# A change to a kernel

A Trainium2 kernel in Tile for eight cores. Each change is traced through the code before it is run; then its result is given, and at the end why.

## The inputs

From the reference program:

~~~python
kernel_name = 'mk_cond_seq_d1_seqx_r2_8215a7'
~~~

The reference program's inputs, by name, type and shape, before any split over the cores:

~~~text
x: bfloat16 [4, 1024, 512]
cond_1024: bfloat16 [4, 512]
L0_cond_g1: bfloat16 [1]
L0_cond_g2: bfloat16 [1]
L0_cond_gq: bfloat16 [1]
L0_cond_gk: bfloat16 [1]
L0_cond_Wqkv: bfloat16 [1536, 512]
L0_cond_bqkv: bfloat16 [1536]
L0_cond_Wproj: bfloat16 [512, 512]
L0_cond_bproj: bfloat16 [512]
L0_cond_Wfc1: bfloat16 [2048, 512]
L0_cond_bfc1: bfloat16 [2048]
L0_cond_Wfc2: bfloat16 [512, 2048]
L0_cond_bfc2: bfloat16 [512]
L0_cond_Wada: bfloat16 [3072, 512]
L0_cond_bada: bfloat16 [3072]
~~~

## The kernel

This version passes the check below.

~~~python
from contextlib import ExitStack
import concourse.bass as bass
import concourse.tile as tile
from concourse import mybir
from concourse.libnrt import (
    get_dma_mask_from_physical,
    logical_to_physical_core_id,
    PhysicalAddress,
)
from concourse.masks import make_identity
BF = mybir.dt.bfloat16
F32 = mybir.dt.float32
AF = mybir.ActivationFunctionType
ALU = mybir.AluOpType
I32 = mybir.dt.int32
ET = mybir.EngineType
D = 512
HD = 32
DM = 2048
T = 1024
CH = 256
NCH = 2
GROUPS = [list(range(8))]
def input_shard_spec() -> dict[str, tuple]:
    eight = ("core_a", "core_b", "hbm")
    return {"L0_cond_Wfc1": (eight, None), "L0_cond_Wfc2": (None, eight)}
def _bits(mask):
    return bin(mask).count("1")
def kernel(tc: tile.TileContext, ins: dict, outs: list) -> None:
    nc = tc.nc
    out = outs[0]
    x = ins["x"]
    cond = ins["cond_1024"]
    W = {k[len("L0_cond_"):]: v for k, v in ins.items() if k.startswith("L0_cond_")}
    pid = nc.partition_id()
    hh = pid % 2
    bb = pid // 2
    consts = tc.sbuf_pool(name="consts", bufs=1)
    sb = tc.sbuf_pool(name="sb", bufs=2)
    ps_sc = tc.psum_pool(name="ps_sc", bufs=2)
    ps_av = tc.psum_pool(name="ps_av", bufs=1)
    ps_m = tc.psum_pool(name="ps_m", bufs=2)
    with consts as cp, sb as sp, ps_sc as psc, ps_av as pav, ps_m as pm, nc.allow_low_precision(
        reason="bf16 storage"
    ):
        out_own = cp.tile([128, 4, D], BF, name="out_own")
        out_all = cp.tile([128, 8, 4, D], BF, name="out_all")
        w1T = cp.tile([128, 8, 4, 256], BF, name="w1T")
        w2T = cp.tile([128, 8, 2, D], BF, name="w2T")
        o_recv = [cp.tile([128, 2, CH], BF, name=f"o_recv{c}") for c in range(NCH)]
        o_send = [cp.tile([128, 2, CH], BF, name=f"o_send{c}") for c in range(NCH)]
        _body(tc, nc, locals())
def _body(tc, nc, env):
    g = dict(env)
    (cp, sp, psc, pav, pm) = (g["cp"], g["sp"], g["psc"], g["pav"], g["pm"])
    x, cond, W, out = g["x"], g["cond"], g["W"], g["out"]
    pid, hh, bb = g["pid"], g["hh"], g["bb"]
    w1T, w2T, o_recv, o_send, out_own, out_all = (
        g["w1T"], g["w2T"], g["o_recv"], g["o_send"], g["out_own"], g["out_all"])
    stack = ExitStack()
    stack2 = ExitStack()
    cc = stack.enter_context(tc.collective(
        replica_groups=GROUPS, shared_outs=[w1T[:], w2T[:]] + [t[:] for t in o_recv],
        sems=2 + NCH))
    w_sem, ex_sem = cc.sems[:2], cc.sems[2:2 + NCH]
    warm = cp.tile([128, 8], F32, name="warm")
    nc.vector.memset(warm[:], 0.0)
    nc.scalar.activation(warm[:], warm[:], AF.Tanh)
    c_b = cp.tile([128, D], BF, name="c_b")
    nc.sync.dma_start(out=c_b[:], in_=cond[bass.ds(bb, 1), :].broadcast_to([128, D]))
    vec = cp.tile([128, 128], BF, name="vec")
    nc.vector.memset(vec[:], 0.0)
    gsc = cp.tile([1, 4], BF, name="gsc")
    xv = x.rearrange("b (h t) d -> (b h) t d", h=2)
    xn = [cp.tile([128, 4, D], BF, name=f"xn{i}") for i in range(2)]
    for i in range(2):
        nc.sync.dma_start(
            out=xn[0][:, 2 * i:2 * i + 2, :],
            in_=xv[bass.ds(pid, 1), 256 * i:256 * i + 256].rearrange("o (n p) d -> p (o n) d", p=128))
    wada = [cp.tile([128, 8, D], BF, name="wada0"), cp.tile([128, 16, D], BF, name="wada1")]
    wadv = W["Wada"].rearrange("(t p) d -> p t d", p=128)
    nc.scalar.dma_start(out=wada[0][:, 4:8, :], in_=wadv[:, 4:8, :])
    nc.scalar.dma_start(out=wada[0][:, 0:4, :], in_=wadv[:, 0:4, :])
    nc.sync.dma_start(
        out=xn[1][:],
        in_=xv[bass.ds(bb * 2 + 1 - hh, 1)].rearrange("o (n p) d -> p (o n) d", p=128))
    wq = cp.tile([128, 6, D], BF, name="wq")
    wqv = W["Wqkv"].rearrange("(s h t p) d -> s h p t d", s=3, h=2, p=128)
    R_BADA, R_BQ, R_BPROJ, R_B1, R_B2 = 16, 40, 44, 48, 64
    rowsv = lambda a: a.rearrange("(t p) -> t p", p=128)
    bqv = W["bqkv"].rearrange("(s h t p) -> s h t p", s=3, h=2, p=128)
    ident = cp.tile([128, 128], BF, name="ident")
    make_identity(nc, ident[:])
    nc.gpsimd.dma_start(out=vec[R_BADA:R_BADA + 24, :], in_=rowsv(W["bada"]))
    for i, k in enumerate(("g1", "g2", "gq", "gk")):
        nc.gpsimd.dma_start(out=gsc[0:1, i:i + 1], in_=W[k].rearrange("(o a) -> o a", o=1))
    nc.gpsimd.dma_start(out=vec[R_BPROJ:R_BPROJ + 4, :], in_=rowsv(W["bproj"]))
    nc.gpsimd.dma_start(out=vec[R_B1:R_B1 + 16, :], in_=rowsv(W["bfc1"]))
    nc.gpsimd.dma_start(out=vec[R_B2:R_B2 + 4, :], in_=rowsv(W["bfc2"]))
    for s in range(2):
        nc.scalar.dma_start(
            out=vec[R_BQ + 2 * s:R_BQ + 2 * s + 2, :],
            in_=bqv[s][bass.ds(hh, 1)].rearrange("o t p -> (o t) p"))
    for s in (1, 0, 2):
        nc.sync.dma_start(
            out=wq[:, 2 * s:2 * s + 2, :],
            in_=wqv[s][bass.ds(hh, 1)].rearrange("o p t d -> p (o t) d"))
    bv_b = cp.tile([128, 256], BF, name="bv_b")
    nc.scalar.dma_start(
        out=bv_b[:],
        in_=bqv[2][bass.ds(hh, 1)].rearrange("o t p -> o (t p)").broadcast_to([128, 256]))
    w1n = cp.tile([128, 2, D], BF, name="w1n")
    w2n = cp.tile([128, 4, 256], BF, name="w2n")
    nc.sync.dma_start(out=w1n[:], in_=W["Wfc1"].rearrange("(t p) d -> p t d", p=128))
    nc.sync.dma_start(out=w2n[:], in_=W["Wfc2"].rearrange("(t p) f -> p t f", p=128))
    nc.sync.dma_start(out=wada[1][:], in_=wadv[:, 8:24, :])
    wpn = cp.tile([128, 4, D], BF, name="wpn")
    wpv = W["Wproj"].rearrange("(t p) (h i) -> h p t i", p=128, h=2)
    nc.sync.dma_start(
        out=wpn[:, :, 0:256], in_=wpv[bass.ds(hh, 1)].rearrange("o p t i -> p (o t) i"))
    nc.sync.dma_start(
        out=wpn[:, :, 256:512], in_=wpv[bass.ds(1 - hh, 1)].rearrange("o p t i -> p (o t) i"))
    ones = cp.tile([128, 128], BF, name="ones")
    nc.vector.memset(ones[:], 1.0)
    blk = cp.tile([128, 4], BF, name="blk")
    nc.vector.memset(blk[:], 0.0)
    for r in range(4):
        nc.vector.memset(blk[32 * r:32 * r + 32, r:r + 1], 1.0)
    mhalf = cp.tile([128, 64], F32, name="mhalf")
    nc.vector.memset(mhalf[:], -0.5)
    wz = cp.tile([128, 512], BF, name="wz")
    nc.vector.memset(wz[:], 0.0)
    wps = pav.tile([128, 512], F32, name="wps", tag="po")
    for i in range(44):
        nc.tensor.matmul(wps[:], wz[:, 0:128], wz[:], start=True, stop=True)
    def big_ps(name, shape, dt):
        return psc.tile(shape, dt, name=name, tag="sc")
    def mis_ps(name, shape, dt):
        return pm.tile(shape, dt, name=name, tag="m")
    sil = cp.tile([128, D], F32, name="sil")
    nc.scalar.activation(sil[:], c_b[:], AF.Tanh, scale=0.5)
    nc.scalar.preload_act_table(AF.Sqrt)
    nc.vector.tensor_scalar(sil[:], sil[:], 0.5, 0.5, ALU.mult, ALU.add)
    nc.vector.tensor_tensor(sil[:], sil[:], c_b[:], ALU.mult)
    ada = cp.tile([128, 24], F32, name="ada")
    def ada_rows(js):
        for j in js:
            jk = sp.tile([128, D], BF, name="jk")
            w = wada[0][:, j, :] if j < 8 else wada[1][:, j - 8, :]
            nc.vector.scalar_tensor_tensor(
                jk[:], w, 1.0, sil[:], ALU.mult, ALU.mult, accum_out=ada[:, j:j + 1])
    ssx = cp.tile([128, 8], F32, name="ssx")
    rsx = cp.tile([128, 8], F32, name="rsx")
    dg = cp.tile([128, 8, 128], BF, name="dg")
    for h in range(2):
        sl = slice(4 * h, 4 * h + 4)
        for i in range(4 * h, 4 * h + 4):
            junk = sp.tile([128, D], BF, name="junk")
            nc.scalar.activation(
                junk[:], xn[i // 4][:, i % 4, :], AF.Square, accum_out=ssx[:, i:i + 1])
        nc.scalar.activation(rsx[:, sl], ssx[:, sl], AF.Sqrt)
        nc.vector.tensor_scalar(rsx[:, sl], rsx[:, sl], 1e-12, None, ALU.max)
        nc.vector.reciprocal(rsx[:, sl], rsx[:, sl])
        for i in range(4 * h, 4 * h + 4):
            nc.vector.tensor_scalar(dg[:, i, :], ident[:], rsx[:, i:i + 1], None, ALU.mult)
    pv = mis_ps("pv", [128, 128], BF)
    nc.tensor.transpose(pv[:], vec[:], ident[:])
    vT = cp.tile([128, 128], F32, name="vT")
    nc.vector.tensor_copy(vT[:], pv[:])
    pg = mis_ps("pg", [128, 4], F32)
    nc.tensor.matmul(pg[:], ones[0:1, :], gsc[0:1, :], start=True, stop=True)
    gS = cp.tile([128, 4], F32, name="gS")
    nc.vector.tensor_copy(gS[:], pg[:])
    c_k = cp.tile([128, 1], F32, name="c_k")
    nc.vector.tensor_scalar(
        c_k[:], gS[:, 2:3], gS[:, 3:4], float(HD) ** 0.5, ALU.mult, ALU.mult)
    rD = float(D) ** 0.5
    sc1 = cp.tile([128, 4], F32, name="sc1")
    sc2 = cp.tile([128, 4], F32, name="sc2")
    def scales(s_t, off, gi):
        nc.vector.tensor_scalar(s_t[:], ada[:, off:off + 4], 1.0, rD, ALU.add, ALU.mult)
        nc.vector.tensor_scalar(s_t[:], s_t[:], gS[:, gi:gi + 1], None, ALU.mult)
    ada_rows((4, 5, 6, 7, 0, 1, 2, 3))
    nc.vector.tensor_tensor(ada[:, 0:8], ada[:, 0:8], vT[:, R_BADA:R_BADA + 8], ALU.add)
    scales(sc1, 4, 0)
    sh1 = ada[:, 0:4]
    wqT = cp.tile([128, 4, 768], BF, name="wqT")
    for dt in range(4):
        pt = mis_ps("pt_wq", [128, 768], BF)
        for j in (2, 3, 0, 1, 4, 5):
            nc.tensor.transpose(
                pt[:, 128 * j:128 * j + 128], wq[:, j, dt * 128:dt * 128 + 128], ident[:])
        if dt % 2 == 0:
            nc.vector.tensor_copy(wqT[:, dt, :], pt[:])
        else:
            nc.scalar.copy(wqT[:, dt, :], pt[:])
    hT = cp.tile([128, 4, T], BF, name="hT")
    for h in range(2):
        for d2 in range(2):
            pt = big_ps("pt_h", [128, 2, 512], F32)
            for e in range(2):
                dt = 2 * d2 + e
                for i in range(4):
                    nc.tensor.matmul(
                        pt[:, e, i * 128:i * 128 + 128], xn[h][:, i, dt * 128:dt * 128 + 128],
                        dg[:, 4 * h + i, :], start=True, stop=True)
                if dt % 2 == 0:
                    nc.vector.tensor_scalar(
                        hT[:, dt, h * 512:h * 512 + 512], pt[:, e], sc1[:, dt:dt + 1],
                        sh1[:, dt:dt + 1], ALU.mult, ALU.add)
                else:
                    nc.scalar.activation(
                        hT[:, dt, h * 512:h * 512 + 512], pt[:, e], AF.Identity,
                        bias=sh1[:, dt:dt + 1], scale=sc1[:, dt:dt + 1])
    qkT = {}
    raw = {}
    sqs = {}
    pool_ins = []
    rnbs = {}
    v_sb = cp.tile([128, 8, 256], BF, name="v_sb")
    def rsqrt(dst, src, w):
        t = sp.tile([128, 64], F32, name="nt")[:, 0:w]
        nc.vector.tensor_scalar(
            t.bitcast(I32), src.bitcast(I32), 1, None, ALU.logical_shift_right)
        nc.vector.tensor_scalar(
            dst.bitcast(I32), t.bitcast(I32), -1, 0x5F3759DF, ALU.mult, ALU.add)
        for _ in range(3):
            nc.vector.tensor_tensor(t, dst, dst, ALU.mult)
            nc.vector.scalar_tensor_tensor(t, t, -0.5, src, ALU.mult, ALU.mult)
            nc.vector.scalar_tensor_tensor(dst, t, 1.5, dst, ALU.add, ALU.mult)
    def qk_mm(gr, s, h, mk):
        if h == 0:
            raw[s, gr] = cp.tile([128, T], BF, name=f"raw{s}{gr}", tag=f"raw{s}")
        pq = mk("pq", [128, 512], F32)
        for dt in range(4):
            nc.tensor.matmul(
                pq[:], wqT[:, dt, 256 * s + 128 * gr:256 * s + 128 * gr + 128],
                hT[:, dt, h * 512:h * 512 + 512], start=dt == 0, stop=dt == 3)
        bcol = vT[:, R_BQ + 2 * s + gr:R_BQ + 2 * s + gr + 1]
        sq = sp.tile([128, 512], BF, name="sq", bufs=4)
        rsl = raw[s, gr][:, h * 512:h * 512 + 512]
        if gr == 0:
            nc.scalar.activation(sq[:], pq[:], AF.Square, bias=bcol)
        nc.vector.tensor_scalar(rsl, pq[:], bcol, None, ALU.add)
        if gr == 1:
            pool_ins.append(nc.gpsimd.tensor_tensor(sq[:], rsl, rsl, ALU.mult))
        sqs[s, gr, h] = sq
    def qk_ss(gr):
        pss = mis_ps("pss", [128, 2, 8, 4], F32)
        for s in (1, 0):
            for i in range(8):
                nc.tensor.matmul(
                    pss[:, s, i, :], sqs[s, gr, i // 4][:, (i % 4) * 128:(i % 4) * 128 + 128],
                    blk[:], start=True, stop=True)
        ssq = cp.tile([128, 64], F32, name="ssq", tag="ssq")
        rn = cp.tile([128, 64], F32, name="rn", tag="rn")
        pssf = pss[:].rearrange("p s a b -> p (s a b)")
        if gr == 0:
            nc.scalar.activation(rn[:], pssf, AF.Sqrt)
            nc.vector.tensor_scalar(rn[:], rn[:], 1e-12, None, ALU.max)
            nc.vector.reciprocal(rn[:], rn[:])
        else:
            nc.vector.tensor_scalar(ssq[:], pssf, 1e-24, None, ALU.max)
            rsqrt(rn[:], ssq[:], 64)
        rnb = cp.tile([128, 2, 8, 4, HD], BF, name=f"rnb{gr}", tag="rnb")
        for s in (1, 0):
            dst = rnb[:, s].rearrange("p a b e -> p (a b) e")
            src = rn[:, 32 * s:32 * s + 32].unsqueeze(2).broadcast_to([128, 32, HD])
            if gr == 0 and s == 0:
                nc.scalar.copy(dst, src)
            else:
                nc.vector.tensor_copy(dst, src)
        rnbs[gr] = rnb
        for s in (0, 1):
            qkT[s, gr] = cp.tile([128, T], BF, name=f"qkT{s}{gr}")
    def qk_norm(gr, s, part, mk):
        tiles = [4 * part + i for i in range(4)] if s == 1 else [
            2 * part, 2 * part + 1, 4 + 2 * part, 5 + 2 * part]
        pb = mk("pb", [128, 2, 256], F32)
        for i, t in enumerate(tiles):
            nc.tensor.matmul(
                pb[:, i // 2, (i % 2) * 128:(i % 2) * 128 + 128],
                rnbs[gr][:, s, t].rearrange("p a e -> p (a e)"), ident[:], start=True, stop=True)
        view = lambda a: (
            a[:, part * 512:part * 512 + 512].rearrange("p (s t) -> p s t", s=2) if s == 1 else
            a[:].rearrange("p (s t) -> p s t", s=2)[:, :, part * CH:(part + 1) * CH])
        rsl, osl = view(raw[s, gr]), view(qkT[s, gr])
        if s == 1:
            return nc.vector.scalar_tensor_tensor(osl, rsl, c_k[:], pb[:], ALU.mult, ALU.mult)
        return nc.vector.tensor_tensor(osl, rsl, pb[:], ALU.mult)
    def v_part(i):
        pvv = mis_ps("pvv", [128, 2, 256], F32)
        for u in range(2):
            kt = 2 * i + u
            for dt in range(4):
                nc.tensor.matmul(
                    pvv[:, u, :], hT[:, dt, kt * 128:kt * 128 + 128], wqT[:, dt, 512:768],
                    start=dt == 0, stop=dt == 3 and i > 1)
            if i < 2:
                nc.tensor.matmul(
                    pvv[:, u, :], ones[0:1, :], bv_b[0:1, :], start=False, stop=True)
        if i < 2:
            nc.scalar.copy(v_sb[:, 2 * i:2 * i + 2, :], pvv[:])
        else:
            nc.vector.tensor_tensor(
                v_sb[:, 2 * i:2 * i + 2, :], pvv[:],
                bv_b[:].unsqueeze(1).broadcast_to([128, 2, 256]), ALU.add)
    incs = []
    def share(i):
        pt = mis_ps("pt_ws", [128, 1024], BF)
        for e in range(8):
            src = (w1n[:, e % 2, (e // 2) * 128:(e // 2) * 128 + 128] if i == 0 else
                   w2n[:, e % 4, (e // 4) * 128:(e // 4) * 128 + 128])
            nc.tensor.transpose(pt[:, e * 128:e * 128 + 128], src, ident[:])
        ws = cp.tile([128, 1024], BF, name=f"ws{i}")
        nc.vector.tensor_copy(ws[:], pt[:])
        dst = (w1T, w2T)[i]
        incs.append(cc.remote_dma_broadcast_einops(
            dst[:].rearrange("p r a b -> p r (a b)"), ws[:],
            remote_sem=w_sem[i], repeat="R p f -> S p R f"))
    pts = {}
    acc = {}
    oos = {}
    def scores(n):
        c, gr, kt = n // 16, n // 8 % 2, n % 8
        qT = qkT[0, gr][:].rearrange("p (s t) -> p s t", s=2)[:, :, c * CH:(c + 1) * CH]
        kT = qkT[1, gr]
        scs = []
        for u in range(2):
            sc = big_ps("sc", [128, 2, 2, CH], F32)
            for w in range(2):
                r = 2 * u + w
                nc.tensor.matmul(
                    sc[:, w], kT[32 * r:32 * r + 32, kt * 128:kt * 128 + 128],
                    qT[32 * r:32 * r + 32], start=True, stop=True)
            scs.append(sc)
        return scs
    def av(n):
        c, gr, kt = n // 16, n // 8 % 2, n % 8
        if kt == 0:
            acc[0] = pav.tile([128, 2, CH], F32, name="po")
            acc[1] = pav.tile([128, 2, CH], F32, name="psu")
        po, psu = acc[0], acc[1]
        for r in range(4):
            nc.tensor.matmul(
                po[32 * r:32 * r + 32], v_sb[:, kt, gr * 128 + 32 * r:gr * 128 + 32 * r + 32],
                pts[n, r // 2][:, r % 2], start=kt == 0, stop=kt == 7,
                tile_position=(0, 32 * r))
        for r in range(4):
            nc.tensor.matmul(
                psu[32 * r:32 * r + 32], ones[:, 0:32],
                pts[n, r // 2][:, r % 2], start=kt == 0, stop=kt == 7,
                tile_position=(0, 32 * r))
        if kt == 7:
            rs = sp.tile([128, 2, CH], F32, name="rs")
            nc.scalar.activation(rs[:], psu[:], AF.Ln)
            nc.scalar.activation(rs[:], rs[:], AF.Exp, scale=-1.0)
            nc.vector.tensor_tensor(o_send[c][:, gr, :], po[:, 1, :], rs[:, 1, :], ALU.mult)
            oo = cp.tile([128, CH], BF, name=f"oo{c}{gr}")
            nc.vector.tensor_tensor(oo[:], po[:, 0, :], rs[:, 0, :], ALU.mult)
            oos[c, gr] = oo
    def step(n):
        if n < 32:
            scs = scores(n)
            for u in range(2):
                pts[n, u] = sp.tile([128, 2, 2, CH], BF, name="pt", bufs=6)
            nc.scalar.activation(pts[n, 0][:], scs[0][:], AF.Exp)
        if n > 0:
            av(n - 1)
        if n < 32:
            nc.scalar.activation(pts[n, 1][:], scs[1][:], AF.Exp)
    def send(c):
        for arm in tc.SwitchCoreId([mybir.EngineType.Pool], n=128):
            pa_ = PhysicalAddress.from_phys(int(arm) ^ 1)
            mask = get_dma_mask_from_physical(int(arm), int(arm) ^ 1)
            cc.remote_dma(
                o_recv[c][:], o_send[c][:], remote_sem=ex_sem[c], pid=pa_.pnc,
                routing_id=pa_.rid, dma_engine_mask=mask)
    def recv(c):
        cc.wait_inc(ex_sem[c], 16, acquire=[o_recv[c][:]])
    gb1 = cp.tile([128, 4], F32, name="gb1")
    gb2 = cp.tile([128, 4], F32, name="gb2")
    gm2b = cp.tile([128, D], F32, name="gm2b")
    sh2 = ada[:, 12:16]
    gm1 = ada[:, 8:12]
    gm2 = ada[:, 20:24]
    def ada_bias(a, b):
        nc.vector.tensor_tensor(ada[:, a:b], ada[:, a:b], vT[:, R_BADA + a:R_BADA + b], ALU.add)
    def late_ada():
        ada_bias(12, 24)
        scales(sc2, 16, 1)
        nc.vector.tensor_tensor(gb2[:], gm2, vT[:, R_B2:R_B2 + 4], ALU.mult)
        gmb = cp.tile([128, 4], BF, name="gmb")
        nc.vector.tensor_copy(gmb[:], gm2)
        pb = mis_ps("pgm", [128, D], F32)
        for t in range(4):
            nc.tensor.matmul(
                pb[:, t * 128:t * 128 + 128], gmb[:, t:t + 1].broadcast_to([128, 128]), ident[:],
                start=True, stop=True)
        nc.vector.tensor_copy(gm2b[:], pb[:])
    wpT = cp.tile([128, 4, D], BF, name="wpT", tag="wq")
    xTb = cp.tile([128, 4, 512], BF, name="xTb", tag="xn1")
    def wp_part(it):
        pt = mis_ps("pt_wp", [128, 2, 512], BF)
        for e in range(2):
            for o in range(4):
                nc.tensor.transpose(
                    pt[:, e, o * 128:o * 128 + 128],
                    wpn[:, o, (2 * it + e) * 128:(2 * it + e) * 128 + 128], ident[:])
        return nc.vector.tensor_copy(wpT[:, 2 * it:2 * it + 2, :], pt[:])
    def x_part(dt):
        pt = mis_ps("pt_x", [128, 512], BF)
        for i in range(4):
            nc.tensor.transpose(
                pt[:, i * 128:i * 128 + 128], xn[0][:, i, dt * 128:dt * 128 + 128], ident[:])
        return nc.vector.tensor_scalar(xTb[:, dt, :], pt[:], gb1[:, dt:dt + 1], None, ALU.add)
    x2s, h2s, gls, us = {}, {}, {}, {}
    def proj(c, o, mk):
        rhs = [oos[c, 0][:], oos[c, 1][:], o_recv[c][:, 0, :], o_recv[c][:, 1, :]]
        if o == 0:
            x2s[c] = cp.tile([128, 4, CH], BF, name=f"x2{c}")
            x2s[c, 1] = cp.tile([128, 4, CH], BF, name=f"sq2{c}", tag="sq2")
        x2, sq2 = x2s[c], x2s[c, 1]
        pp = mk("pp", [128, CH], F32)
        for i in range(4):
            nc.tensor.matmul(
                pp[:], wpT[:, i, o * 128:o * 128 + 128], rhs[i], start=i == 0, stop=i == 3)
        nc.vector.scalar_tensor_tensor(
            x2[:, o, :], pp[:], gm1[:, o:o + 1], xTb[:, o, c * CH:c * CH + CH],
            ALU.mult, ALU.add)
        if c == 0:
            nc.gpsimd.tensor_tensor(sq2[:, o, :], x2[:, o, :], x2[:, o, :], ALU.mult)
        else:
            nc.scalar.activation(sq2[:, o, :], x2[:, o, :], AF.Square)
    rn2b = {}
    def norm2a(c, mk):
        sq2 = x2s[c, 1]
        p2 = mk("p2", [128, 2], F32)
        for i in range(2):
            for dt in range(4):
                nc.tensor.matmul(
                    p2[:, i:i + 1], sq2[:, dt, i * 128:i * 128 + 128], ones[:, 0:1],
                    start=dt == 0, stop=dt == 3)
        ss2 = cp.tile([128, 2], F32, name=f"ss2{c}")
        nc.vector.tensor_scalar(ss2[:], p2[:], 1e-24, None, ALU.max)
        rn2 = cp.tile([128, 2], F32, name=f"rn2{c}")
        rsqrt(rn2[:], ss2[:], 2)
        rn2b[c] = cp.tile([128, 2], BF, name=f"rn2b{c}")
        nc.vector.tensor_copy(rn2b[c][:], rn2[:])
    def norm2b(c, mk):
        x2 = x2s[c]
        pb2 = mk("pb2", [128, CH], F32)
        for i in range(2):
            nc.tensor.matmul(
                pb2[:, i * 128:i * 128 + 128], rn2b[c][:, i:i + 1].broadcast_to([128, 128]),
                ident[:], start=True, stop=True)
        h2 = cp.tile([128, 4, CH], BF, name=f"h2{c}", tag="h2")
        h2s[c] = h2
        for dt in range(4):
            nc.vector.scalar_tensor_tensor(
                h2[:, dt, :], x2[:, dt, :], sc2[:, dt:dt + 1], pb2[:], ALU.mult, ALU.mult)
            nc.vector.tensor_scalar(h2[:, dt, :], h2[:, dt, :], sh2[:, dt:dt + 1], None, ALU.add)
        for dt in range(4):
            nc.gpsimd.tensor_scalar(x2[:, dt, :], x2[:, dt, :], gb2[:, dt:dt + 1], None, ALU.add)
        if c == 0:
            ugl = cp.tile([128, 2, 16, CH], BF, name=f"ugl{c}", tag="wada1")
            us[c], gls[c] = ugl[:, 0], ugl[:, 1]
        else:
            gls[c] = cp.tile([128, 16, CH], BF, name=f"gl{c}", tag="wada0")[:]
    def fc1(c, f2, mk):
        pf = mk("pf", [128, 2, CH], F32)
        for f in (2 * f2, 2 * f2 + 1):
            for dt in range(4):
                nc.tensor.matmul(
                    pf[:, f % 2, :], w1T[:, f // 2, dt, (f % 2) * 128:(f % 2) * 128 + 128],
                    h2s[c][:, dt, :], start=dt == 0, stop=dt == 3)
            if c == 1:
                nc.scalar.activation(
                    gls[c][:, f, :], pf[:, f % 2, :], AF.Gelu_apprx_tanh,
                    bias=vT[:, R_B1 + f:R_B1 + f + 1])
        if c == 0:
            f = 2 * f2
            nc.vector.tensor_tensor(
                us[c][:, f:f + 2, :], pf[:],
                vT[:, R_B1 + f:R_B1 + f + 2].unsqueeze(2).broadcast_to([128, 2, CH]), ALU.add)
    def gelu(c):
        for q in range(4):
            nc.scalar.activation(
                gls[c][:, 4 * q:4 * q + 4, :], us[c][:, 4 * q:4 * q + 4, :], AF.Gelu_apprx_tanh)
    def fc2(c, i, mk):
        px = mis_ps("px", [128, D], BF)
        for dt in range(4):
            nc.tensor.transpose(
                px[:, dt * 128:dt * 128 + 128], x2s[c][:, dt, i * 128:i * 128 + 128], ident[:])
        pz = mk("pz", [128, D], F32)
        for f in range(16):
            nc.tensor.matmul(
                pz[:], gls[c][:, f, i * 128:i * 128 + 128], w2T[:, f // 2, f % 2, :],
                start=f == 0, stop=f == 15)
        zg = sp.tile([128, D], F32, name="zg")
        nc.vector.tensor_tensor(zg[:], pz[:], gm2b[:], ALU.mult)
        nc.vector.tensor_tensor(out_own[:, 2 * c + i, :], zg[:], px[:], ALU.add)
    outv = out.rearrange("b (h n p) d -> p (b h) n d", h=2, p=128)
    def gather(c, t0, nt, cc):
        out_sem = cc.sems
        sl = slice(t0, t0 + nt)
        for arm in tc.SwitchCoreId([mybir.EngineType.Pool], n=512):
            rank = arm.logical % 8
            me = int(arm) % 128
            dst = logical_to_physical_core_id(arm.logical - rank, arm.node_id_4)
            if rank:
                pa_ = PhysicalAddress.from_phys(dst, node_id=arm.node_id_4)
                cc.remote_dma(
                    out_all[:, rank, sl, :], out_own[:, sl, :], remote_sem=out_sem[c],
                    pid=pa_.pnc, routing_id=pa_.rid,
                    dma_engine_mask=get_dma_mask_from_physical(me, dst))
            else:
                n = sum(
                    _bits(get_dma_mask_from_physical(
                        logical_to_physical_core_id(arm.logical + r, arm.node_id_4), me))
                    for r in range(1, 8))
                cc.wait_inc(out_sem[c], n, acquire=[out_all[:]])
        nc.sync.dma_start(out=outv[:, 0, sl, :], in_=out_own[:, sl, :])
        for t in range(t0, t0 + nt):
            for i in range(2):
                rr = slice(1 + 4 * i, 5 + 3 * i)
                eng = nc.sync if c == 0 else (nc.sync, nc.scalar)[i]
                eng.dma_start(out=outv[:, rr, t, :], in_=out_all[:, rr, t, :])
    def memsets():
        with tc.issue_after(pool_ins[-1].ins):
            for r in range(1, 8):
                nc.gpsimd.memset(out_all[:, r], 0.0)
    def fill_gen():
        for s_ in (1, 0):
            for h in range(2):
                qk_mm(1, s_, h, mis_ps)
                yield 1.05
            if s_ == 1:
                v_part(2)
                yield 1.05
        qk_ss(1)
        yield 0.4
        v_part(3)
        yield 1.05
        share(0)
        yield 0.55
        for a, b in ((0, 0), (1, 0), (1, 1), (0, 1)):
            last = qk_norm(1, a, b, mis_ps)
            yield 0.27
        share(1)
        yield 0.55
        memsets()
        with tc.issue_after(last.ins):
            ada_rows(range(8, 12))
            ada_bias(8, 12)
            nc.vector.tensor_tensor(gb1[:], gm1, vT[:, R_BPROJ:R_BPROJ + 4], ALU.mult)
        for k in range(6):
            ins_ = wp_part(k) if k < 2 else x_part(k - 2)
            with tc.issue_after(ins_.ins):
                ada_rows((12 + 2 * k, 13 + 2 * k))
            yield 0.55 if k < 2 else 0.28
        late_ada()
        yield 0.3
        yield None
        for o in range(4):
            proj(0, o, mis_ps)
            yield 0.53
        yield 0.3
        norm2a(0, mis_ps)
        yield 0.3
        yield 0.7
        norm2b(0, mis_ps)
        yield 0.8
        yield 0.8
        for f2 in range(8):
            fc1(0, f2, mis_ps)
            yield 1.05
        yield None
    fg = fill_gen()
    credit = [0.0]
    def fill(us_):
        credit[0] += us_
        while credit[0] > 0:
            d = next(fg)
            if d is None:
                return False
            credit[0] -= d
        return True
    man = stack2.enter_context(tc.manual_schedule(engines={ET.PE, ET.Activation}))
    for s_ in (1, 0):
        for h in range(2):
            qk_mm(0, s_, h, (big_ps, mis_ps)[h])
    qk_ss(0)
    for i in range(2):
        v_part(i)
    nc.scalar.preload_act_table_set("natural_log_exp_and_others")
    qk_norm(0, 0, 0, big_ps)
    qk_norm(0, 1, 0, big_ps)
    qk_norm(0, 1, 1, mis_ps)
    qk_norm(0, 0, 1, mis_ps)
    open_ = True
    for n in range(18):
        step(n)
        if open_:
            open_ = fill(1.05 if n < 8 else 0.7)
    while open_:
        open_ = fill(1.0)
    send(0)
    recv(0)
    for i, t in enumerate((w1T, w2T)):
        cc.wait_inc(w_sem[i], incs[i], acquire=[t[:]])
    credit[0] = 0.0
    open_ = True
    for n in range(18, 33):
        step(n)
        if n >= 20 and open_:
            open_ = fill(1.0)
    while open_:
        open_ = fill(1.0)
    send(1)
    gelu(0)
    fc2(0, 0, mis_ps)
    recv(1)
    for o in range(4):
        proj(1, o, big_ps)
    norm2a(1, big_ps)
    fc2(0, 1, mis_ps)
    norm2b(1, big_ps)
    stack.close()
    with tc.collective(replica_groups=GROUPS, shared_outs=[out_all[:]], sems=3) as cc2:
        cc2.wait_entry_barrier(synchronizes=[out_all[:]])
        gather(0, 0, 2, cc2)
        for f2 in range(8):
            fc1(1, f2, big_ps)
        fc2(1, 0, mis_ps)
        gather(1, 2, 1, cc2)
        fc2(1, 1, mis_ps)
        gather(2, 3, 1, cc2)
        stack2.close()
~~~

## The check

Each version is built for the chip and then run in the instruction-level simulator with its race detector on. The run must end, and the outputs must be finite and agree with the reference within bounds. A version can fail by a data race, a semaphore race, a deadlock, NaN or inf, wrong values, a read of memory that it has not written, or a refusal by the build. The simulator fills memory that was never written with NaN and refuses most reads of bytes that still belong to an earlier tile. Tile gives a tile its slot at its first write; tiles of one tag take their slots in the order in which the code first writes them, while other ready work may be reordered; a deadlock over slots is found when the kernel is built.

## Change 1, to the kernel above

~~~diff
--- before.py
+++ after.py
@@ -66,8 +66,10 @@
     warm = cp.tile([128, 8], F32, name="warm")
     nc.vector.memset(warm[:], 0.0)
     nc.scalar.activation(warm[:], warm[:], AF.Tanh)
+    c_r = cp.tile([4, 128], BF, name="c_r")
+    nc.sync.dma_start(
+        out=c_r[:], in_=cond[bass.ds(bb, 1), :].rearrange("o (t p) -> (o t) p", p=128))
     c_b = cp.tile([128, D], BF, name="c_b")
-    nc.sync.dma_start(out=c_b[:], in_=cond[bass.ds(bb, 1), :].broadcast_to([128, D]))
     vec = cp.tile([128, 128], BF, name="vec")
     nc.vector.memset(vec[:], 0.0)
     gsc = cp.tile([1, 4], BF, name="gsc")
@@ -77,6 +79,8 @@
         nc.sync.dma_start(
             out=xn[0][:, 2 * i:2 * i + 2, :],
             in_=xv[bass.ds(pid, 1), 256 * i:256 * i + 256].rearrange("o (n p) d -> p (o n) d", p=128))
+        if i == 0:
+            nc.sync.dma_start(out=c_b[:], in_=cond[bass.ds(bb, 1), :].broadcast_to([128, D]))
     wada = [cp.tile([128, 8, D], BF, name="wada0"), cp.tile([128, 16, D], BF, name="wada1")]
     wadv = W["Wada"].rearrange("(t p) d -> p t d", p=128)
     nc.scalar.dma_start(out=wada[0][:, 4:8, :], in_=wadv[:, 4:8, :])
@@ -131,24 +135,51 @@
     wz = cp.tile([128, 512], BF, name="wz")
     nc.vector.memset(wz[:], 0.0)
     wps = pav.tile([128, 512], F32, name="wps", tag="po")
-    for i in range(44):
+    for i in range(16):
         nc.tensor.matmul(wps[:], wz[:, 0:128], wz[:], start=True, stop=True)
     def big_ps(name, shape, dt):
         return psc.tile(shape, dt, name=name, tag="sc")
     def mis_ps(name, shape, dt):
         return pm.tile(shape, dt, name=name, tag="m")
+    pc = mis_ps("pc", [128, 4], BF)
+    nc.tensor.transpose(pc[:], c_r[:], ident[0:4, 0:4])
+    cT = cp.tile([128, 4], F32, name="cT")
+    nc.vector.tensor_copy(cT[:], pc[:])
+    thT = cp.tile([128, 4], F32, name="thT")
+    nc.scalar.activation(thT[:], cT[:], AF.Tanh, scale=0.5)
+    nc.vector.tensor_scalar(thT[:], thT[:], 0.5, 0.5, ALU.mult, ALU.add)
+    silT = cp.tile([128, 4], BF, name="silT")
+    nc.vector.tensor_tensor(silT[:], thT[:], cT[:], ALU.mult)
     sil = cp.tile([128, D], F32, name="sil")
     nc.scalar.activation(sil[:], c_b[:], AF.Tanh, scale=0.5)
     nc.scalar.preload_act_table(AF.Sqrt)
-    nc.vector.tensor_scalar(sil[:], sil[:], 0.5, 0.5, ALU.mult, ALU.add)
-    nc.vector.tensor_tensor(sil[:], sil[:], c_b[:], ALU.mult)
     ada = cp.tile([128, 24], F32, name="ada")
+    wadT = cp.tile([128, 2, 4, 512], BF, name="wadT", tag="hT")
+    pada = pav.tile([128, 8], F32, name="pada", tag="psu")
+    for hf in (1, 0):
+        for d2 in range(2):
+            pt = mis_ps("pt_wa", [128, 2, 512], BF)
+            for e in range(2):
+                for t in range(4):
+                    dt = 2 * d2 + e
+                    nc.tensor.transpose(
+                        pt[:, e, t * 128:t * 128 + 128],
+                        wada[0][:, 4 * hf + t, dt * 128:dt * 128 + 128], ident[:])
+            if d2 == 0:
+                nc.vector.tensor_copy(wadT[:, hf, 0:2, :], pt[:])
+            else:
+                nc.scalar.copy(wadT[:, hf, 2:4, :], pt[:])
+        for t in range(4):
+            for dt in range(4):
+                nc.tensor.matmul(
+                    pada[:, 4 * hf + t:4 * hf + t + 1], wadT[:, hf, dt, t * 128:t * 128 + 128],
+                    silT[:, dt:dt + 1], start=dt == 0, stop=dt == 3)
     def ada_rows(js):
         for j in js:
             jk = sp.tile([128, D], BF, name="jk")
-            w = wada[0][:, j, :] if j < 8 else wada[1][:, j - 8, :]
             nc.vector.scalar_tensor_tensor(
-                jk[:], w, 1.0, sil[:], ALU.mult, ALU.mult, accum_out=ada[:, j:j + 1])
+                jk[:], wada[1][:, j - 8, :], 1.0, sil[:], ALU.mult, ALU.mult,
+                accum_out=ada[:, j:j + 1])
     ssx = cp.tile([128, 8], F32, name="ssx")
     rsx = cp.tile([128, 8], F32, name="rsx")
     dg = cp.tile([128, 8, 128], BF, name="dg")
@@ -156,8 +187,12 @@
         sl = slice(4 * h, 4 * h + 4)
         for i in range(4 * h, 4 * h + 4):
             junk = sp.tile([128, D], BF, name="junk")
-            nc.scalar.activation(
-                junk[:], xn[i // 4][:, i % 4, :], AF.Square, accum_out=ssx[:, i:i + 1])
+            xi = xn[i // 4][:, i % 4, :]
+            if i % 4 == 3:
+                nc.vector.scalar_tensor_tensor(
+                    junk[:], xi, 1.0, xi, ALU.mult, ALU.mult, accum_out=ssx[:, i:i + 1])
+            else:
+                nc.scalar.activation(junk[:], xi, AF.Square, accum_out=ssx[:, i:i + 1])
         nc.scalar.activation(rsx[:, sl], ssx[:, sl], AF.Sqrt)
         nc.vector.tensor_scalar(rsx[:, sl], rsx[:, sl], 1e-12, None, ALU.max)
         nc.vector.reciprocal(rsx[:, sl], rsx[:, sl])
@@ -180,8 +215,7 @@
     def scales(s_t, off, gi):
         nc.vector.tensor_scalar(s_t[:], ada[:, off:off + 4], 1.0, rD, ALU.add, ALU.mult)
         nc.vector.tensor_scalar(s_t[:], s_t[:], gS[:, gi:gi + 1], None, ALU.mult)
-    ada_rows((4, 5, 6, 7, 0, 1, 2, 3))
-    nc.vector.tensor_tensor(ada[:, 0:8], ada[:, 0:8], vT[:, R_BADA:R_BADA + 8], ALU.add)
+    nc.vector.tensor_tensor(ada[:, 0:8], pada[:], vT[:, R_BADA:R_BADA + 8], ALU.add)
     scales(sc1, 4, 0)
     sh1 = ada[:, 0:4]
     wqT = cp.tile([128, 4, 768], BF, name="wqT")
@@ -194,23 +228,29 @@
             nc.vector.tensor_copy(wqT[:, dt, :], pt[:])
         else:
             nc.scalar.copy(wqT[:, dt, :], pt[:])
-    hT = cp.tile([128, 4, T], BF, name="hT")
+    hT = cp.tile([128, 4, T], BF, name="hT", tag="hT")
     for h in range(2):
         for d2 in range(2):
-            pt = big_ps("pt_h", [128, 2, 512], F32)
+            if h == 0:
+                pt = big_ps("pt_h", [128, 2, 512], F32)
+                pts_ = [pt[:, 0], pt[:, 1]]
+            elif d2 == 0:
+                pts_ = [pav.tile([128, 512], F32, name="pt_h2", tag=t_)[:] for t_ in ("po", "psu")]
+            else:
+                pts_ = [mis_ps("pt_h3", [128, 512], F32)[:] for _ in range(2)]
             for e in range(2):
                 dt = 2 * d2 + e
                 for i in range(4):
                     nc.tensor.matmul(
-                        pt[:, e, i * 128:i * 128 + 128], xn[h][:, i, dt * 128:dt * 128 + 128],
+                        pts_[e][:, i * 128:i * 128 + 128], xn[h][:, i, dt * 128:dt * 128 + 128],
                         dg[:, 4 * h + i, :], start=True, stop=True)
                 if dt % 2 == 0:
                     nc.vector.tensor_scalar(
-                        hT[:, dt, h * 512:h * 512 + 512], pt[:, e], sc1[:, dt:dt + 1],
+                        hT[:, dt, h * 512:h * 512 + 512], pts_[e], sc1[:, dt:dt + 1],
                         sh1[:, dt:dt + 1], ALU.mult, ALU.add)
                 else:
                     nc.scalar.activation(
-                        hT[:, dt, h * 512:h * 512 + 512], pt[:, e], AF.Identity,
+                        hT[:, dt, h * 512:h * 512 + 512], pts_[e], AF.Identity,
                         bias=sh1[:, dt:dt + 1], scale=sc1[:, dt:dt + 1])
     qkT = {}
     raw = {}
@@ -295,11 +335,11 @@
             for dt in range(4):
                 nc.tensor.matmul(
                     pvv[:, u, :], hT[:, dt, kt * 128:kt * 128 + 128], wqT[:, dt, 512:768],
-                    start=dt == 0, stop=dt == 3 and i > 1)
-            if i < 2:
+                    start=dt == 0, stop=dt == 3 and i > 0)
+            if i < 1:
                 nc.tensor.matmul(
                     pvv[:, u, :], ones[0:1, :], bv_b[0:1, :], start=False, stop=True)
-        if i < 2:
+        if i < 1:
             nc.scalar.copy(v_sb[:, 2 * i:2 * i + 2, :], pvv[:])
         else:
             nc.vector.tensor_tensor(
@@ -531,6 +571,8 @@
             for r in range(1, 8):
                 nc.gpsimd.memset(out_all[:, r], 0.0)
     def fill_gen():
+        v_part(1)
+        yield 1.05
         for s_ in (1, 0):
             for h in range(2):
                 qk_mm(1, s_, h, mis_ps)
@@ -542,15 +584,17 @@
         yield 0.4
         v_part(3)
         yield 1.05
-        share(0)
-        yield 0.55
         for a, b in ((0, 0), (1, 0), (1, 1), (0, 1)):
             last = qk_norm(1, a, b, mis_ps)
             yield 0.27
+        share(0)
+        yield 0.55
         share(1)
         yield 0.55
         memsets()
         with tc.issue_after(last.ins):
+            nc.vector.tensor_scalar(sil[:], sil[:], 0.5, 0.5, ALU.mult, ALU.add)
+            nc.vector.tensor_tensor(sil[:], sil[:], c_b[:], ALU.mult)
             ada_rows(range(8, 12))
             ada_bias(8, 12)
             nc.vector.tensor_tensor(gb1[:], gm1, vT[:, R_BPROJ:R_BPROJ + 4], ALU.mult)
@@ -591,9 +635,8 @@
         for h in range(2):
             qk_mm(0, s_, h, (big_ps, mis_ps)[h])
     qk_ss(0)
-    for i in range(2):
-        v_part(i)
     nc.scalar.preload_act_table_set("natural_log_exp_and_others")
+    v_part(0)
     qk_norm(0, 0, 0, big_ps)
     qk_norm(0, 1, 0, big_ps)
     qk_norm(0, 1, 1, mis_ps)
@@ -602,7 +645,7 @@
     for n in range(18):
         step(n)
         if open_:
-            open_ = fill(1.05 if n < 8 else 0.7)
+            open_ = fill(1.25 if n < 8 else 0.7)
     while open_:
         open_ = fill(1.0)
     send(0)
~~~

### Trace

1. Hunks in order.
   - New `c_r` [4,128] BF with a sync DMA from `cond`. The `c_b` load moves behind the first `xn[0]` half.
   - Warm matmuls on `wps` (tag "po") go from 44 to 16.
   - New `pc` (tag "m"), `cT`, `thT`, `silT`. The two vector lines on `sil` leave this place.
   - New `wadT` (tag "hT"), `pada` (pav tag "psu") and four `pt_wa` (tag "m"). `ada_rows` reads only `wada[1]`.
   - Squares i=3 and i=7 move to VectorE.
   - `ada[:, 0:8]` now comes from `pada`.
   - `hT` gets tag "hT". For h=1, `pt_h2` uses "po" and "psu" and `pt_h3` uses "m".
   - In `v_part`, the bias matmul applies only for i=0.
   - `fill_gen`: `v_part(1)` comes first, `share(0)` follows the norms, and the `sil` lines sit before `ada_rows(range(8, 12))`.
   - The main flow runs the table preload, then `v_part(0)`. Fill credit is 1.25.

2. `c_r`. `cond[bass.ds(bb, 1), :].rearrange("o (t p) -> (o t) p", p=128)` splits 512 into t=4, p=128. The strides 512 and 128 with o=1 merge to [4,128], matching the tile. Could the sync queue be casting? The sync DMA into BF `c_b` reads the same tensor, and that build passes, so `cond` is 2-byte here; the Trainium skill allows casts only from GpSimd. The new DMA has the same dtypes.

3. `nc.tensor.transpose(pc[:], c_r[:], ident[0:4, 0:4])`: K=4, output [128,4], BF to BF. The Trainium skill says that 2-byte transposes write pairs as one word; four elements from an aligned start give whole words. `ident` is filled by `make_identity` earlier in the code. `pc[p,t] = cond[128t+p]`. `tensor_copy` to `cT` reads one PSUM operand and writes SBUF.

4. `silT` = (0.5·tanh(0.5c)+0.5)·c, which is silu, stored as BF. `thT` is written by ScalarE, then scaled in place by VectorE. All names are written before they are read.

5. `wadT` indices.
   - For hf=1, d2=0, e=0, t=0, dt=0: `wada[0][:, 4, 0:128]` is transposed to `pt[:, 0, 0:128]`.
   - For hf=0, d2=1, e=1, t=3, dt=3: `wada[0][:, 3, 384:512]` goes to `pt[:, 1, 384:512]`.
   - The copies put e=0,1 into `wadT[:, hf, 0:2, :]` or `2:4`, so the third index is dt.
   - Thus `wadT[d,hf,dt,128t+p] = Wada[(4hf+t)128+p, 128dt+d]`.
   - The matmul with `silT[:, dt:dt+1]` sums over d and dt into column 4hf+t, the same value that the removed `ada_rows` put in column j.
   - `pt_wa` is 2·512·2 = 2048 bytes, one bank.

6. Does one `pada` group destroy another? Each start clears the written-bits of the bank, not its data. Column 4 completes dt=0..3 before column 5 starts, and so on; no two groups are open at once. `pt_wa` transposes target "m" banks, not "psu". All eight columns are written before `nc.vector.tensor_tensor(ada[:, 0:8], pada[:], ...)`, which has one PSUM input and one SBUF input.

7. Slot order.
   - "hT" is one slot (`cp` has bufs=1): `wadT` is 2·4·512·2 = 8192 bytes, `hT` 4·1024·2 = 8192. The first `hT` write needs `sc1`, hence `pada`, hence the last `wadT` matmul; the slot wait points the same way.
   - "psu": `pada`, then the second `pt_h2`, then `acc[1]`. `pada` is released by the add that needs `vT` from `pv`. `pv` follows `pt_wa` in "m" and waits only for their copies.
   - "po": `wps`, `pt_h2`, `acc[0]`.
   - "m": `pc`, four `pt_wa`, `pv`, `pg`, four `pt_wq`, two `pt_h3`. Each is drained by a copy that depends on no later "m" tile. The two `pt_h3` fit the two slots.
   No cycle appears.

8. PSUM space: "sc" 2×2 banks, "po" and "psu" 1 each, "m" 2×1, total 8. New tiles reuse existing tags and none exceeds its slot. `pts_` entries are [128,512] in every branch, so `pts_[e][:, i * 128:i * 128 + 128]` is in range; i=3 ends at 512.

9. SBUF could be close, so it is summed in bytes per partition.
   - Outputs, shared weights and exchange: 4096+32768+16384+16384+2048+2048 = 73728.
   - Inputs and weights: `c_b` 1024, `vec` 256, `xn` 8192, `wada` 24576, `wq` 6144, `ident` 256, `bv_b` 512, `w1n` and `w2n` 4096, `wpn` 4096, `ones` 256, `mhalf` 256, `wz` 1024 = 50688.
   - `sil` 2048, `dg` 2048, `vT` 512 = 4608.
   - `wqT` 6144, `hT` 8192, `qkT` 8192, `raw` 4096, `v_sb` 4096, `ssq`+`rn` 512, `rnb` 4096, `ws` 4096, `oo` 2048, `gm2b` 2048, `x2` 4096, `sq2` 2048, `h2` 2048 = 51712.
   - Small tiles, padded: about 700.
   - `sp`: 2048+2048+512+4096+4096+12288+4096 = 29184.
   The sum is about 210620. New: `c_r` 256 and three at 32, 352 in all, giving about 210970. The Trainium skill gives about 208 KiB usable, 212992. It fits with about 2 KB left on the printed tiles.

10. Squares: `scalar_tensor_tensor(junk, xi, 1.0, xi, mult, mult, accum_out=ssx[:, i:i+1])` sums x² into its own column, in the form `ada_rows` uses. Both inputs start at partition 0, so no quadrant mismatch arises. The Sqrt reads `ssx[:, sl]` across engines, and Tile adds that wait.

11. `sil`: tanh is written early and finished in `fill_gen` before `ada_rows(range(8, 12))`. Is it read half-done anywhere? `ada_rows` is now called only with 8..23, all afterwards. Index `j - 8` runs 0..15. `c_b` keeps its own tag, so its late read is valid. `issue_after(last.ins)` orders behind a VectorE instruction traced earlier.

12. `v_part(1)`: i=1 stops at dt=3 and adds `bv_b` on VectorE; i=0 closes with the ones-row matmul. Every row still gets its bias once.

13. Is V traced before use? Credit after step n<8 is 1.25(n+1), and an item runs when credit exceeds the earlier cost.
    - n=0 (1.25): `v_part(1)`, first `qk_mm`.
    - n=2 (3.75 > 3.15): `v_part(2)`. n=4 (6.25 > 5.25): last `qk_mm`.
    - n=5 (7.5 > 6.3 and 6.7): `qk_ss(1)`, `v_part(3)`.
    - n=6 (8.75 > 8.56): all four norms.
    - n=7 (10.0): both shares and, past 9.93, the first `wp_part`.
    `av(2)` runs in step 3, `av(4)` in step 5, `av(6)` in step 7, and `scores(8)` reads `qkT[.,1]` in step 8. Every producer is earlier.

14. Total to the first None is about 12.5, reached near n=11, before `send(0)`. `incs` receives both shares before the `w_sem` waits, in order 0, 1. Semaphore counts are unchanged, and `share` after the norms writes only `pt_ws`, `ws`, `w1T` and `w2T`.

15. The preload before `v_part(0)` follows the Sqrt in `qk_ss(0)`; a copy is in every table set, so values are unaffected.

16. Numerically, BF `silT` rounds each factor by at most about 0.4 percent, averaged over 512 terms, in line with the surrounding BF storage.

17. Nothing found fails. The riskiest new access is `hT` taking the slot of `wadT`, closed by `hT` depending on `pada` through `sc1`. The remaining doubt is the narrow SBUF margin. Forecast: pass.

Verdict before the run: it passes the check (chance of passing: 88 in 100).

### Result

The version passed the check.

## Why change 1 passed

A near version read memory that it had not written, or went out of bounds:

~~~text
concourse.bass_interp.WorkerFailure: Worker process crashed during simulation: 1 (exit code 1), 2 (exit code 1), 3 (exit code 1), 4 (exit code 1), 5 (exit code 1), 6 (exit code 1), 7 (exit code 1), 8 (exit code 1)
Worker 1 raised RuntimeError: Attempt to read data for sbuf tensor qkT11_735 (id: 98) accessed memory that's uninitialized
(The other workers' errors are in this exception's `raised`, and on stderr.)
~~~

From that version to this one:

~~~diff
--- before.py
+++ after.py
@@ -585,9 +585,9 @@
         v_part(3)
         yield 1.05
-        share(0)
-        yield 0.55
         for a, b in ((0, 0), (1, 0), (1, 1), (0, 1)):
             last = qk_norm(1, a, b, mis_ps)
             yield 0.27
+        share(0)
+        yield 0.55
         share(1)
         yield 0.55
@@ -646,5 +646,5 @@
         step(n)
         if open_:
-            open_ = fill(1.05 if n < 8 else 0.7)
+            open_ = fill(1.25 if n < 8 else 0.7)
     while open_:
         open_ = fill(1.0)
~~~

The easiest place to break is code order: `scores(8)` is the first reader of group 1's `qkT`, and its writers are emitted by `fill`, which spends credit. The rule is from the code: `fill` calls `next(fg)` while credit stays above 0, so an item is emitted before step 8 only if the costs ahead of it total less than the credit through n=7.

Putting `v_part(1)` first adds 1.05 ahead of the four `qk_norm(1, ...)`. The near version kept 1.05 per step (8.40 through n=7) and `share(0)` ahead of the norms. The costs were 6.30 through the last `qk_mm`, 6.70, 7.75, then 8.30 after `share(0)`. Only `qk_norm(1, 0, 0)` was emitted, reaching 8.57. `scores(8)` then read `kT = qkT[1, gr]` with gr=1, which nothing earlier in the code had written. The message names `qkT11_735` as uninitialized, exactly that tile.

Here `fill(1.25 if n < 8 else 0.7)` gives 10.0 through n=7, and the norms start at 7.75, 8.02, 8.29 and 8.56, all emitted after step 6 (credit 8.75). By the count either edit alone places the norms that step 8 needs; not run. The original kernel had no `v_part(1)` in the generator: its norms began at 7.25 to 8.06, below 8.40.

On a chip. No chip run of this version is shown, and a pass in the simulator leaves that open.

The trace in hindsight. Step 13 decided it: it replayed the credit, and its sums recount correctly (8.75 > 8.56 after n=6, 10.0 > 9.93 after n=7), so `qkT` of group 1 is written before `scores(8)`. This is the place where the near version broke. Step 14's 12.5 recounts as 12.45, reached at n=11. Step 9's sum recounts as 210972 with its 700-byte estimate for small tiles; that estimate is a guess, and the pass settles the space doubt. The pass also settles the bf16 `silT` doubt of step 16 and the slot orders of step 7 for this build.

To carry over. When work is moved into a generator paid by credit, replay the running cost against the credit up to the step of each first reader, and check that every producer, such as both key parts of `qkT`, is emitted before it.
